# A change to a kernel

A Trainium2 kernel in raw Bass. Each change is traced through the code before it is run; then its result is given, and at the end why.

## The inputs

From the reference program:

~~~python
kernel_name = 'mk_adaln_ffn_d2_seqx_r4_790d44'
~~~

The reference program's inputs, by name, type and shape:

~~~text
x: float32 [4, 512, 512]
fside_BxSxS_0: float32 [4, 512, 512]
cond_512: float32 [4, 128]
L0_cond_w: float32 [512]
L0_cond_u: float32 [512]
L0_ffn_router_scale: float32 [512]
L0_ffn_gate_w: float32 [512, 8]
L0_ffn_gate_up: float32 [8, 512, 1024]
L0_ffn_down: float32 [8, 512, 512]
L0_ffn_per_expert_scale: float32 [8]
L1_cond_w: float32 [512]
L1_cond_u: float32 [512]
L1_ffn_Wg: float32 [512, 8]
L1_ffn_w1: float32 [8, 512, 2048]
L1_ffn_w2: float32 [8, 2048, 512]
~~~

## The kernel

This version passes the check below. Parts that the changes do not touch are left out, as marked.

~~~python
from contextlib import ExitStack
import numpy as np
import concourse.bass as bass
from concourse import mybir
F32 = mybir.dt.float32
F32R = mybir.dt.float32r
BF16 = mybir.dt.bfloat16
I32 = mybir.dt.int32
U32 = mybir.dt.uint32
ALU = mybir.AluOpType
ACT = mybir.ActivationFunctionType
AX = mybir.AxisListType
P = 128
B, T, D = 4, 512, 512
S = B * T
NT = S // P
KD = D // P
TB = T // P
E = 8
NQ = B * KD
F0 = 512
F1 = 2048
CAP = 640
NG = 40
NTAB = NG + 4
# ... lines 26 to 32 left out
NTX = CAP // P
# ... lines 34 to 38 left out
XRD = 2
# ... lines 40 to 43 left out
ROUTE = ((0, 0, NT), (1, 0, NT // 2), (1, NT // 2, NT))
def static_wait(eng, sem, value):
    if isinstance(value, int) and value <= 0:
        return
    eng.wait_ge(sem, value)
def adaln_moe_kernel(nc, x, fs_t, params, rowpar, gu, dn, wc, out):
    ctx = ExitStack()
    with ctx:
        def sb(name, shape, dt):
            return ctx.enter_context(nc.sbuf_tensor(name, shape, dt))
        def sem(name):
            return ctx.enter_context(nc.semaphore(name))
# ... lines 56 to 58 left out
        ratio_d = nc.dram_tensor("ratio_d", (NQ, P, TB, P), F32, kind="Internal").ap()
# ... lines 60 to 64 left out
        iota_t = sb("iota_t", [P, NTAB], F32)
# ... lines 66 to 74 left out
        prel = sb("prel", [P, 2, NT], F32)
        wpart = sb("wpart", [P, 3, 2, NT], BF16)
# ... lines 77 to 101 left out
        top = sb("top", [P, NT, E], F32)
# ... lines 103 to 111 left out
        ends = sb("ends", [P, E], F32)
        base = sb("base", [P, E], F32)
        eidf = sb("eidf", [P, NTAB], F32)
        eidi = sb("eidi", [P, NTAB], I32)
        chgi = sb("chgi", [P, NTAB], I32)
        vali = sb("vali", [P, NTAB], I32)
        moref = sb("moref", [P, 3, E + 1], F32)
        more = sb("more", [P, 3, E + 1], I32)
        slotf = sb("slotf", [P, 2, NT], F32)
        kept = sb("kept", [P, 2, NT], F32)
        wtok = sb("wtok", [P, 2, NT], F32)
# ... lines 123 to 127 left out
        def at(kb, name, shape, dt):
            nbytes = int(np.prod(shape[1:])) * (2 if dt == BF16 else 4)
            off = int(kb * 1024)
            assert arena0 + off + nbytes <= nc.sbuf_usable_end, (name, off + nbytes, nc.sbuf_usable_end - arena0)
            return nc.alloc_sbuf_tensor_at(name, shape, dt, offset=arena0 + off)
# ... lines 133 to 137 left out
        a_at = 72
        cA = {}
        for n, deep in (("kT", 2), ("e1", 2), ("e20", 2), ("e21", 2), ("ek", 2), ("ekv", 2), ("nb", 2), ("db", 2),
# ... lines 141 to 147 stand in the diff
        def place_of(w, n):
            return w[:, bass.ds(n, 1), :, :].rearrange("p o k f -> p (o k) f")
        wplace = cmp_m[:, :, :].rearrange("p e j -> p (e j)")[:, 0:NTAB].bitcast(I32)
# ... lines 151 to 157 left out
        rgu = [at(124 + 16 * i, f"rgu{i}", [P, KD, 2 * F0], F32) for i in range(2)]
        rdn = [at(156 + 8 * i, f"rdn{i}", [P, KD, D], F32) for i in range(2)]
        cD = {n: at(172 + 2 * i, "D_" + n, [P, T], F32)
# ... lines 161 to 167 stand in the diff
                    at(kb + 11, f"idxv{l}", [P, 2, NT, 2, NG], BF16), at(kb + 16, f"wtsv{l}", [P, 2, NT, 3, NG], BF16))
        ohlo, ohhi, idxv, wtsv = zip(tables(0, 0), tables(32, 1))
        XTh = at(64, "XTh", [P, 2, KD, CAP], F32R)
        XTl = at(84, "XTl", [P, 2, KD, CAP], F32R)
        hth = [at(112 + 3 * i, f"hth{i}", [P, W4 + WB], F32R) for i in range(2)]
        htl = [at(118 + 3 * i, f"htl{i}", [P, W4 + WB], F32R) for i in range(2)]
# ... lines 174 to 181 stand in the diff
            return w[p][:, KD * HC:].rearrange("p (s d) -> p s d", s=2)
        bank = [ctx.enter_context(nc.psum_tensor(f"bank{i}", [P, 512], F32)) for i in range(8)]
        dec = bank[7][:, 0:2 * B * KD].rearrange("p (l b c) -> p l b c", l=2, b=B)
        TR = [bank[0], bank[1]]
        HTB = [bank[2], bank[3]]
# ... lines 187 to 191 left out
        TXS = [bank[7], bank[6]]
        def quad(bk):
            return bk[:, :].rearrange("p (k f) -> p k f", k=4)
        s_par = sem("params_in")
        s_x = sem("x_in")
        s_zero = sem("zero_made")
# ... lines 198 to 203 stand in the diff
        s_vset = sem("vector_setup_steps")
        s_aset = sem("scalar_setup_steps")
# ... lines 206 to 218 left out
        s_ht, s_hte, s_lg = sem("h_turned"), sem("h_turned_copied"), sem("logits")
# ... lines 220 to 237 left out
        c_ekv, c_nf, c_nb, c_df, c_db = (sem("D_" + n) for n in ("ekv", "nf", "nb", "df", "db"))
        c_dd, c_dv, c_s1, c_s2, c_den = (sem("D_" + n) for n in ("dd", "dv", "s1", "s2", "den"))
        c_num, c_rat, c_tr, c_rt, c_out = (sem("D_" + n) for n in ("num", "rat", "tr", "rt", "ratio_stored"))
        e_x = [sem(f"E_x1_in{i}") for i in range(8)]
        e_r = [sem(f"E_ratio_in{i}") for i in range(8)]
        e_sg, e_h = sem("E_sigmoid"), sem("E_h")
        f_xg = [sem(f"F_rows_in{i}") for i in range(NTX)]
        f_w = [sem(f"F_weights_in{i}") for i in range(2)]
        f_wh1, f_wl1 = sem("F_w1_hi"), sem("F_w1_lo")
        f_wh2, f_wl2 = sem("F_w2_hi"), sem("F_w2_lo")
# ... lines 248 to 251 left out
        end_c = [sem(f"routing_ended{l}") for l in range(2)]
        end_d = sem("layer0_ended")
        end_f = sem("layer1_ended")
        def stage_ended(eng, s, of=5):
            eng.drain().then_inc(s, 1)
            eng.wait_ge(s, of)
        block = ctx.enter_context(nc.Block())
        @block.sync
        def _(sp):
# ... lines 261 to 286 left out
            sp.wait_ge(s_zero, 1)
            for l in range(2):
# ... lines 289 to 295 stand in the diff
                sp.dma_start(hbuf[0][bass.ds(b * T, T), :].rearrange("(j p) d -> p j d", p=P),
                             h_rows[:, bass.ds(b * TB, TB), :]).then_inc(s_hs[0], 16)
            def stage_a(b):
# ... lines 299 to 311 stand in the diff
                sp.wait_ge(s_euo[p], 16 * NQ // 2)
            sp.wait_ge(s_zout, 16 * NZ)
            sp.wait_ge(s_hs[0], 16 * B)
            stage_ended(sp, end_c[0])
            def load_gu(t, p):
                e = sp.value_load(eidi[0:1, bass.ds(t, 1)], min_val=0, max_val=E - 1)
                c = sp.value_load(chgi[0:1, bass.ds(t, 1)], min_val=0, max_val=1)
                static_wait(sp, d_lgu, t - 1)
# ... lines 320 to 322 left out
            def load_dn(t, p):
                e = sp.value_load(eidi[0:1, bass.ds(t, 1)], min_val=0, max_val=E - 1)
                c = sp.value_load(chgi[0:1, bass.ds(t, 1)], min_val=0, max_val=1)
                static_wait(sp, d_ldn, t - 1)
# ... lines 327 to 332 stand in the diff
            load_dn(1, 1)
            for n, src in (("kT", fs_t), ("ek", ek_d), ("e21", eu_d)):
                sp.dma_start(cD[n][:, :], src[0]).then_inc(c_in, 16)
# ... lines 336 to 338 left out
            def stage_d(i, more_chunks):
                for p in range(2):
                    if p == 1 and more_chunks:
                        sp.wait_ge(c_num, i + 1)
                        sp.wait_ge(c_db, i + 1)
                        for n, src in (("kT", fs_t), ("ek", ek_d), ("e21", eu_d)):
                            sp.dma_start(cD[n][:, :], src[i + 1]).then_inc(c_in, 16)
# ... lines 346 to 349 left out
            with sp.Fori(NQ - 1, NG // 2 - 1) as i:
                stage_d(i, False)
            for p in range(2):
# ... lines 353 to 365 stand in the diff
                sp.wait_ge(e_h, j + 1)
# ... lines 367 to 379 stand in the diff
            for p in range(2):
                sp.wait_ge(f_w[p], 16 * NGRP)
            stage_ended(sp, end_f)
            sp.wait_ge(f_yo, 16 * NG)
        @block.gpsimd
        def _(pl):
# ... lines 386 to 394 left out
            pl.wait_ge(s_const, 7)
# ... lines 396 to 399 left out
            g.tensor_copy(iota_t[:, :], iota_i[:, 0:NTAB]).then_inc(s_const, 1)
# ... lines 401 to 414 left out
            def stage_a(b, first):
                for ct in range(KD):
                    p, q = ct % 2, b * KD + ct
                    pl.wait_ge(s_dd, q + 1)
                    static_wait(pl, s_num, q - 1)
# ... lines 420 to 423 left out
                    pl.wait_ge(s_nb, q + 1)
                    g.tensor_tensor(cA["nf"][:, ct, :], cA["nf"][:, ct, :], cA["nb"][:, p, :], ALU.add)\
                     .then_inc(s_s1, 1)
                    pl.wait_ge(s_db, q + 1)
                    g.tensor_tensor(cA["df"][:, ct, :], cA["df"][:, ct, :], cA["db"][:, p, :], ALU.add)\
                     .then_inc(s_s2, 1)
                    pl.wait_ge(s_s2, q + 1)
# ... lines 431 to 433 left out
            with pl.Fori(1, B) as b:
                stage_a(b, False)
# ... lines 436 to 441 stand in the diff
                if t >= XRD:
                    pl.wait_ge(d_tx, t - XRD + 1)
                g.indirect_dma_start(xr[n][:, :], None, hbuf[0][:, :],
                                     bass.IndirectOffsetOnAxis(idx[0][:, t:t + 1], 0),
                                     bounds_check=HROWS - 1, oob_is_err=False).then_inc(d_xr[n], 16)
            def scatter_d(t):
                pl.wait_ge(d_ye, t + 1)
                if t >= 1:
                    pl.wait_ge(d_yo, 16 * t)
                g.indirect_dma_start(out[:, :], bass.IndirectOffsetOnAxis(idx[0][:, t:t + 1], 0), yb[t % 2][:, :], None,
                                     bounds_check=HROWS - 1, oob_is_err=True, compute_op=ALU.add).then_inc(d_yo, 16)
            for t in range(XRD):
                gather_d(t)
            def lo_dn(t, p):
                c = pl.value_load(chgi[0:1, bass.ds(t, 1)], min_val=0, max_val=1)
                pl.wait_ge(d_hdn, t + 1)
                static_wait(pl, d_ldn, t)
# ... lines 459 to 489 stand in the diff
            scatter_d(NG - 2)
# ... lines 491 to 498 stand in the diff
                        pl.wait_ge(f_tx, NTX * (e - 1) + j + 1)
                    g.indirect_dma_start(xg[j][:, :], None, hbuf[1][:, :],
                                         bass.IndirectOffsetOnAxis(idx[1][:, NTX * e + j:NTX * e + j + 1], 0),
                                         bounds_check=HROWS - 1, oob_is_err=False).then_inc(f_xg[j], 16)
            def scatter_f(e, j):
                t = NTX * e + j
                static_wait(pl, f_yo, 16 * t)
# ... lines 506 to 518 stand in the diff
                if g4 == 0 and e + 1 < E:
                    gather_f(e + 1)
                added = range(4 * g4, min(4 * g4 + 4, NTX)) if e >= 1 else ()
# ... lines 522 to 538 left out
            pl.wait_ge(f_yo, 16 * NG)
            stage_ended(pl, end_f)
        @block.scalar
        def _(act):
# ... lines 543 to 548 left out
            act.wait_ge(s_aset, 3)
            s.activation(dcy[:, :, :], ew[:, :, :], ACT.Exp, scale=-1.0).then_inc(s_aset, 1)
# ... lines 551 to 557 stand in the diff
                     .then_inc(s_sq, 1)
            def exps(b, ct):
                p, q = ct % 2, b * KD + ct
                act.wait_ge(s_kin[p], 16 * (2 * b + ct // 2 + 1))
                static_wait(act, s_ekv, q - 1)
                s.activation(cA["e1"][:, p, :], cA["kT"][:, p, :], ACT.Exp).then_inc(s_e1, 1)
                static_wait(act, s_dd, q - 1)
                s.activation(cA["e20"][:, p, :], cA["kT"][:, p, :], ACT.Exp,
                             bias=u_col[0][:, ct:ct + 1]).then_inc(s_e20, 1)
                static_wait(act, s_euo[p], 16 * (2 * b + ct // 2))
                s.activation(cA["e21"][:, p, :], cA["kT"][:, p, :], ACT.Exp,
                             bias=u_col[1][:, ct:ct + 1]).then_inc(s_e21, 1)
            def first_inverse(q, n):
                act.wait_ge(s_dm, q + 1)
                s.activation(cA["r0"][:, n, :], cA["dd"][:, n, :], ACT.Ln).then_inc(s_ln, 1)
# ... lines 573 to 578 stand in the diff
                    if not isinstance(b, int) or q >= 2:
# ... lines 580 to 582 left out
                    if isinstance(b, int) and q == 3:
                        act.wait_ge(s_x, 16 * B)
# ... lines 585 to 587 left out
            stage_a(0)
# ... lines 589 to 594 stand in the diff
                route_tile(0, j, j)
            def softmax(n):
# ... lines 597 to 607 stand in the diff
                static_wait(act, d_gu, t - 1)
                static_wait(act, d_hgu, t)
                s.activation(tick[0:1, 1:2], tick[0:1, 0:1], ACT.Copy)
# ... lines 611 to 613 left out
                s.activation(tick[0:1, 2:3], tick[0:1, 0:1], ACT.Copy).then_inc(d_hgu, 1)
            def hi_dn(t, p, n_in):
                c = act.value_load(chgi[0:1, bass.ds(t, 1)], min_val=0, max_val=1)
                act.wait_ge(d_rdn[p], 16 * n_in)
                static_wait(act, d_dn, t - 1)
                static_wait(act, d_hdn, t)
# ... lines 620 to 623 left out
                s.activation(tick[0:1, 4:5], tick[0:1, 0:1], ACT.Copy).then_inc(d_hdn, 1)
            def hi_x(t, p):
                act.wait_ge(d_tx, t + 1)
                s.activation(xth[p][:, :, :], quad(TX), ACT.Copy).then_inc(d_xh, 1)
# ... lines 628 to 637 left out
            def stage_d(i, first, turn, nxt=True):
                for p in range(2):
# ... lines 640 to 649 left out
                    if p == 0 and turn:
                        act.wait_ge(c_tr, i - 1)
                        s.activation(rtb[:, :, :], quad(TRD), ACT.Copy).then_inc(c_rt, 1)
                        act.wait_ge(c_rt, i - 1)
                        act.dma_start(ratio_d[i - 2], rtb[:, :, :]).then_inc(c_out, 16)
                    hi_dn(t + 1, 1 - p, i + 1 + p)
                    if p == 1 and turn:
                        act.wait_ge(c_out, 16 * (i - 1))
# ... lines 658 to 665 left out
            for j in range(NT):
                act.wait_ge(e_x[j % 8], 16 * (j // 8 + 1))
                if j >= 2:
                    act.wait_ge(e_h, j - 1)
                s.activation(sgx[j % 2][:, :], xin[j % 8][:, :], ACT.Sigmoid).then_inc(e_sg, 1)
                if j >= 1:
                    route_tile(1, j - 1, j - 1)
# ... lines 673 to 695 stand in the diff
            for G in range(NGRP):
# ... lines 697 to 714 left out
                if g == 3:
                    act.wait_ge(f_y, 4 * G + 4)
                    static_wait(act, f_yo, 16 * NTX * e)
                    for j in range(NTX):
                        s.activation(yo[j][:, :], bank[j][:, :], ACT.Copy,
                                     scale=wts[1][:, NTX * e + j:NTX * e + j + 1]).then_inc(f_ye, 1)
            stage_ended(act, end_f)
        @block.tensor
        def _(pe):
# ... lines 724 to 728 left out
            def turn_h(l, j):
                static_wait(pe, s_hte, NT * l + j - 1)
                turn_rows(HTB[j % 2], lambda k: h_rows[:, j, k * P:(k + 1) * P]).then_inc(s_ht, 1)
            def logits(l, j):
                pe.wait_ge(s_hte, NT * l + j + 1)
# ... lines 734 to 740 stand in the diff
            pe.wait_ge(s_vset, 15)
            for q in range(NQ + 8):
                if 7 <= q < NT + 7:
                    pe.wait_ge(s_h, (q - 7) // TB * KD + KD)
                    turn_h(0, q - 7)
                if 2 <= q < NQ + 2:
                    pe.wait_ge(s_rat, q - 1)
                    static_wait(pe, s_h, q - 3)
# ... lines 749 to 751 left out
            def ranks(n):
                l, j0, j1 = ROUTE[n]
# ... lines 754 to 765 left out
            def slot_tokens(n):
                l, j0, j1 = ROUTE[n]
                for k in range(2):
                    pe.wait_ge(s_oh, 2 * n + k + 1)
                    for j in range(j0, j1):
                        last = m.matmul(IDXB[l], ohlo[l][:, k, j, :],
                                        idxv[l][:, k, j, :, :].rearrange("p n g -> p (n g)"),
                                        start=(j0 == 0 and k == 0 and j == 0), stop=(j1 == NT and k == 1 and j == NT - 1),
# ... lines 774 to 792 stand in the diff
                turn_rows(TX, lambda k: xr[n][:, k * P:(k + 1) * P]).then_inc(d_tx, 1)
# ... lines 794 to 817 left out
            def down(t, p, some, n):
                pe.wait_ge(d_al, t + 1)
                pe.wait_ge(d_ldn, t + 1)
# ... lines 821 to 826 stand in the diff
                even = row_tile(t)
# ... lines 828 to 832 left out
                if turn:
                    pe.wait_ge(c_rat, i - 1)
                    turn_rows(TRD, lambda j: cD["rat"][:, j * P:(j + 1) * P]).then_inc(c_tr, 1)
# ... lines 836 to 848 left out
            for j in range(NT + 1):
# ... lines 850 to 853 left out
                    logits(1, j - 1)
# ... lines 855 to 864 stand in the diff
                turn_rows(txb, lambda k: xg[n][:, k * P:(k + 1) * P]).then_inc(f_tx, 1)
            def hidden1(f, sub, wp, xp, four, five, not_four):
# ... lines 867 to 873 left out
                with pe.If(five):
                    static_wait(pe, f_hl, 2 * f)
                    part(1, W3, WB)
                static_wait(pe, f_hl, 2 * f - 1)
# ... lines 878 to 898 left out
            def row_counts(e):
                return [pe.value_load(more[0:1, n, bass.ds(e, 1)], min_val=0, max_val=1) for n in range(3)]
            for st in range(NTX):
# ... lines 902 to 907 stand in the diff
                for q in range(4):
# ... lines 909 to 917 left out
                    if ahead and after:
                        pe.wait_ge(f_xl, NTX * (e + 2))
# ... lines 920 to 924 left out
                    if q == 0:
                        pe.wait_ge(f_wl2, 2 * G + 1)
                    if q == 2:
                        pe.wait_ge(f_wl2, 2 * G + 2)
# ... lines 929 to 937 left out
        def _(dve):
# ... lines 939 to 955 left out
            def scan(dst, src, d, reverse):
                st = slice(None, None, -1) if reverse else slice(None)
# ... lines 958 to 978 left out
                v.tensor_tensor(cA["nf"][:, ct, :], cA["nf"][:, ct, :], cA["dv"][:, ct % 2, :], ALU.add)\
# ... lines 980 to 985 left out
                v.tensor_tensor(cA["nf"][:, ct, :], cA["nf"][:, ct, :], cA["r0"][:, ct, :], ALU.mult).then_inc(s_a, 1)
# ... lines 987 to 1021 left out
            def link(ins):
                steps[0] += 1
                ins.then_inc(s_vr, 1)
                dve.wait_ge(s_vr, steps[0])
            def over_e(a):
                return a.unsqueeze(2).to_broadcast([P, a.shape[1], E])
            def choose(n):
                l, j0, j1 = ROUTE[n]
                js, nj = slice(j0, j1), j1 - j0
# ... lines 1031 to 1057 left out
                v.tensor_tensor(msk[:, js, :], oh[:, 0, js, :], oh[:, 1, js, :], ALU.add).then_inc(s_mk, 1)
            def place(n):
                l, j0, j1 = ROUTE[n]
                js = slice(j0, j1)
                dve.wait_ge(s_rk, n + 1)
                rank = RK[:, j0 * E:j1 * E].rearrange("p (j e) -> p j e", e=E)
                if l == 0:
# ... lines 1065 to 1071 left out
                    link(v.tensor_tensor(pos[:, :, :], rank, base[:, :].unsqueeze(1).to_broadcast([P, NT, E]), ALU.add))
                    link(v.tensor_tensor(cmp_t[:, :, :], ends[:, :].unsqueeze(1).to_broadcast([P, NTAB, E]),
                                         iota_t[:, :].unsqueeze(2).to_broadcast([P, NTAB, E]), ALU.is_le))
# ... lines 1075 to 1090 stand in the diff
                    link(v.memset(moref[:, :, :], 0.0))
                    for n in range(2):
                        last = v.tensor_scalar(moref[:, n, 0:E], TOT[:, 0:E], float(LIM[n]), None, ALU.is_gt)
# ... lines 1094 to 1100 stand in the diff
                link(v.tensor_reduce(slotf[:, :, js], tmp8[:, :, js, :], AX.X, ALU.add))
                if l == 1:
                    link(v.tensor_scalar(kept[:, :, js], slotf[:, :, js], float(CAP), None, ALU.is_lt))
# ... lines 1104 to 1110 left out
            def one_hots(n):
                l, j0, j1 = ROUTE[n]
                js, nj = slice(j0, j1), j1 - j0
# ... lines 1114 to 1123 left out
                for k in range(2):
# ... lines 1125 to 1129 left out
                    v.tensor_tensor(ohlo[l][:, k, js, :], lof[:, k, js].unsqueeze(2).to_broadcast([P, nj, P]),
                                    iota_c[:, :].unsqueeze(1).to_broadcast([P, nj, P]), ALU.is_equal)\
                     .then_inc(s_oh, 1)
            def tokens_of_slots(l):
# ... lines 1134 to 1140 stand in the diff
                    link(v.reciprocal(wsum[:, :], wsum[:, :]))
                    pes = rowp[:, B * P:B * P + E].unsqueeze(1).to_broadcast([P, NT, E])
                    for k in range(2):
                        last = v.tensor_tensor(tmp8[:, k, :, :], oh[:, k, :, :], pes, ALU.mult)
                    link(last)
                    link(v.tensor_reduce(pesk[:, :, :], tmp8[:, :, :, :], AX.X, ALU.add))
                    for k in range(2):
                        last = v.tensor_tensor(wtok[:, k, :], top[:, :, k], wsum[:, :], ALU.mult)
                    link(last)
# ... lines 1150 to 1176 stand in the diff
                if half == 0:
                    dve.wait_ge(d_hgu, t + 1)
                static_wait(dve, d_lgu, t)
# ... lines 1180 to 1190 left out
            def terms(q):
                dve.wait_ge(c_in, 48 * (q + 1))
                v.tensor_tensor(cD["df"][:, :], cD["ek"][:, :], cD["kT"][:, :], ALU.mult).then_inc(c_ekv, 1)
                static_wait(dve, c_dm, q)
                v.scalar_tensor_tensor(cD["dd"][:, :], cD["e21"][:, :], E30, cD["ek"][:, :],
                                       ALU.min, ALU.subtract).then_inc(c_dd, 1)
# ... lines 1197 to 1202 left out
            def scans_den(q):
                d = dec[:, 1, :, :].rearrange("p b c -> p (b c)")[:, bass.ds(q, 1)]
                dve.wait_ge(c_nb, q + 1)
                scan(cD["df"], cD["ek"], d, False).then_inc(c_df, 1)
                scan(cD["db"], cD["ek"], d, True).then_inc(c_db, 1)
            def num(q):
                dve.wait_ge(c_s1, q + 1)
                static_wait(dve, c_rat, q)
                v.tensor_tensor(cD["num"][:, :], cD["nf"][:, :], cD["e21"][:, :], ALU.add).then_inc(c_num, 1)
            def bound(q):
                dve.wait_ge(c_den, q + 1)
                v.tensor_scalar(cD["inv"][:, :], cD["dd"][:, :], 1e-8, None, ALU.max).then_inc(c_dm, 1)
            def inverse(q):
                dve.wait_ge(c_dm, q + 1)
                v.reciprocal(cD["inv"][:, :], cD["inv"][:, :]).then_inc(c_inv, 1)
            def ratio1(q):
                dve.wait_ge(c_inv, q + 1)
                static_wait(dve, c_tr, q)
                v.scalar_tensor_tensor(cD["rat"][:, :], cD["num"][:, :], -1.0, cD["inv"][:, :],
                                       ALU.mult, ALU.mult).then_inc(c_rat, 1)
# ... lines 1223 to 1228 stand in the diff
                    t = 2 * i + p
                    if p == 0 or nxt:
                        lo_x(t + 1, 1 - p)
                    dve.wait_ge(d_gelu, t + 1)
                    v.tensor_tensor(ga[:, :], ga[:, :], UP[:, :], ALU.mult).then_inc(d_act, 1)
# ... lines 1234 to 1258 left out
            def h1(j):
                dve.wait_ge(e_sg, j + 1)
                dve.wait_ge(e_r[j % 8], 16 * (j // 8 + 1))
                v.scalar_tensor_tensor(h_rows[:, j, :], sgx[j % 2][:, :], gsc[:, j // TB:j // TB + 1],
                                       rin[j % 8][:, :], ALU.mult, ALU.mult).then_inc(e_h, 1)
            for j in range(NT):
                h1(j)
# ... lines 1266 to 1279 stand in the diff
                                ALU.subtract).then_inc(f_xl, 1)
            def lo_h(f, p):
                for h, (c, n) in enumerate(PART):
# ... lines 1283 to 1293 stand in the diff
                for q in range(4):
                    f = 4 * G + q
# ... lines 1296 to 1302 left out
                if g == 3 and e + 1 < E:
                    for j in range(NTX):
                        dve.wait_ge(f_ye, NTX * e + j + 1)
# ... lines 1306 to 1339 left out
~~~

## The check

Each version is built for the chip and then run in the instruction-level simulator with its race detector on. The run must end, and the outputs must be finite and agree with the reference within bounds. A version can fail by a data race, a semaphore race, a deadlock, NaN or inf, wrong values, a read of memory that it has not written, or a refusal by the build. The simulator fills memory that was never written with NaN and refuses most reads of bytes that still belong to an earlier tile.

## Change 1, to the kernel above

~~~diff
--- before.py
+++ after.py
@@ -141,7 +141,7 @@
                         ("dv", 2), ("rat", 2), ("nf", 4), ("df", 4), ("dd", 4), ("r0", 4)):
             cA[n] = at(a_at, "A_" + n, [P, deep, T], F32)
             a_at += 2 * deep
-        hT = at(a_at, "hT", [P, 2, KD, P], F32)
+        hT = [at(a_at, "hT0", [P, 2, KD, P], F32), at(104, "hT1", [P, 2, KD, P], F32)]
         sqj = at(a_at + 4, "sqj", [P, D], F32)
         wgu = at(0, "wgu", [P, 4, KD, 2 * F0], F32R)
         wdn = at(64, "wdn", [P, 4, KD, D], F32R)
@@ -161,7 +161,7 @@
               for i, n in enumerate(("kT", "ek", "e21", "nf", "nb", "df", "db", "dd", "num", "inv", "rat"))}
         rtb = at(110, "rtb", [P, TB, P], F32)
         xin = [at(64 + 2 * i, f"xin{i}", [P, D], F32) for i in range(8)]
-        rin = [at(80 + 2 * i, f"rin{i}", [P, D], F32) for i in range(8)]
+        rin = [at(172 + 2 * i, f"rin{i}", [P, D], F32) for i in range(8)]
         sgx = [at(100 + 2 * i, f"sgx{i}", [P, D], F32) for i in range(2)]
         def tables(kb, l):
             return (at(kb, f"ohlo{l}", [P, 2, NT, P], BF16), at(kb + 8, f"ohhi{l}", [P, 2, NT, NG], BF16),
@@ -174,8 +174,8 @@
         xg = [at(2 * i, f"xg{i}", [P, D], F32) for i in range(NTX)]
         yo = [at(128 + 2 * i, f"yo{i}", [P, D], F32) for i in range(5)]
         wrw = [at(144 + 8 * i, f"wrw{i}", [P, 2048], F32) for i in range(2)]
-        wch = [at(160 + 8 * i, f"wch{i}", [P, 2048], F32R) for i in range(2)]
-        wcl = [at(176 + 8 * i, f"wcl{i}", [P, 2048], F32R) for i in range(2)]
+        wch = [at(kb, f"wch{i}", [P, 2048], F32R) for i, kb in enumerate((160, 12))]
+        wcl = [at(kb, f"wcl{i}", [P, 2048], F32R) for i, kb in enumerate((56, 176))]
         def w1c(w, p):
             return w[p][:, 0:KD * HC].rearrange("p (k f) -> p k f", k=KD)
         def w2c(w, p):
@@ -198,6 +198,7 @@
         s_zout = sem("zero_filled")
         s_xo = sem("x_to_out")
         s_hs = [sem(f"h_stored{i}") for i in range(2)]
+        s_tab, s_more = sem("tile_tables"), sem("row_counts")
         s_oh, s_idxp, s_idx = sem("slot_one_hots"), sem("slot_tokens_summed"), sem("slot_tokens")
         s_wv, s_wtp, s_wt = sem("weight_terms"), sem("slot_weights_summed"), sem("slot_weights")
         s_const = sem("pool_constants")
@@ -289,7 +290,7 @@
                 sp.dma_start(hbuf[l][S:HROWS, :], zero[:, :]).then_inc(s_zout, 16)
             sp.dma_start(out[S:HROWS, :], zero[:, :]).then_inc(s_zout, 16)
             def copy_x(b):
-                sp.dma_start(out[b * T:(b + 1) * T, :], x[b * TB:(b + 1) * TB].rearrange("j p d -> (j p) d"))\
+                sp.dma_start(out[bass.ds(b * T, T), :], x[bass.ds(b * TB, TB)].rearrange("j p d -> (j p) d"))\
                   .then_inc(s_xo, 16)
             def store_h(b):
                 sp.wait_ge(s_h, (b + 1) * KD)
@@ -299,13 +300,13 @@
                 for ct in range(KD):
                     load_k(b, ct)
                     store_e(b if ct >= 2 else b - 1, (ct + 2) % KD)
+                copy_x(b - 1)
                 store_h(b - 1)
             with sp.Fori(1, B) as b:
                 stage_a(b)
             store_e(B - 1, 2)
             store_e(B - 1, 3)
-            for b in range(B):
-                copy_x(b)
+            copy_x(B - 1)
             store_h(B - 1)
             for p in range(2):
                 sp.wait_ge(s_eko[p], 16 * NQ // 2)
@@ -327,6 +328,7 @@
                 sp.dma_start(rdn[p][:, :, :].rearrange("p k f -> p (k f)"),
                              dn[bass.ds(e, 1)].rearrange("o p f -> (o p) f"), cond=c,
                              bounds_check="skip_entire_dma").then_inc(d_rdn[p], 16)
+            sp.wait_ge(s_tab, 5)
             load_gu(0, 0)
             load_dn(0, 0)
             load_gu(1, 1)
@@ -353,13 +355,19 @@
                 sp.wait_ge(d_rgu[p], 16 * (NG // 2 + 1))
                 sp.wait_ge(d_rdn[p], 16 * (NG // 2 + 1 - p))
             sp.wait_ge(s_xo, 16 * B)
+            def load_ratio(j):
+                b0 = j // TB * KD
+                sp.dma_start(rin[j % 8][:, :].rearrange("p (c f) -> p c f", c=KD),
+                             ratio_d[b0:b0 + KD, :, j % TB, :].rearrange("c p f -> p c f")).then_inc(e_r[j % 8], 16)
+            sp.wait_ge(c_out, 16 * NQ)
+            for j in range(8):
+                load_ratio(j)
             stage_ended(sp, end_d)
             def load_x1(j):
-                n = j % 8
-                sp.dma_start(xin[n][:, :], out[j * P:(j + 1) * P, :]).then_inc(e_x[n], 16)
-                b0 = j // TB * KD
-                sp.dma_start(rin[n][:, :].rearrange("p (c f) -> p c f", c=KD),
-                             ratio_d[b0:b0 + KD, :, j % TB, :].rearrange("c p f -> p c f")).then_inc(e_r[n], 16)
+                sp.dma_start(xin[j % 8][:, :], out[j * P:(j + 1) * P, :]).then_inc(e_x[j % 8], 16)
+            def load_w(c, src, p):
+                static_wait(sp, f_wl2, c - 1)
+                sp.dma_start(wrw[p][:, :], wc[src]).then_inc(f_w[p], 16)
             for j in range(8):
                 load_x1(j)
             for j in range(NT):
@@ -367,13 +375,13 @@
                 sp.dma_start(hbuf[1][j * P:(j + 1) * P, :], h_rows[:, j, :]).then_inc(s_hs[1], 16)
                 if j + 8 < NT:
                     load_x1(j + 8)
+                    load_ratio(j + 8)
+                if j == NT - 8:
+                    load_w(0, 0, 0)
+                if j == NT - 6:
+                    load_w(1, 1, 1)
             sp.wait_ge(s_hs[1], 16 * NT)
             stage_ended(sp, end_c[1])
-            def load_w(c, src, p):
-                static_wait(sp, f_wl2, c - 1)
-                sp.dma_start(wrw[p][:, :], wc[src]).then_inc(f_w[p], 16)
-            load_w(0, 0, 0)
-            load_w(1, 1, 1)
             with sp.Fori(0, NGRP - 1) as G:
                 for p in range(2):
                     load_w(2 * G + 2 + p, 2 * G + 2 + p, p)
@@ -436,6 +444,7 @@
             inverse_check(NQ - 2, 2)
             inverse_check(NQ - 1, 3)
             stage_ended(pl, end_c[0])
+            pl.wait_ge(s_tab, 5)
             pl.wait_ge(s_idx, 1)
             def gather_d(t):
                 n = t % XRD
@@ -459,31 +468,32 @@
                 carry_wait(7)
                 with pl.If(c):
                     n = pl.value_load(wplace[0:1, bass.ds(t, 1)], min_val=0, max_val=2)
-                    g.tensor_tensor(place_of(wdn, n + 1), rdn[p][:, :, :], place_of(wdn, n).bitcast(F32), ALU.subtract)
+                    for k in range(KD):
+                        g.tensor_tensor(place_of(wdn, n + 1)[:, k, :], rdn[p][:, k, :],
+                                        place_of(wdn, n)[:, k, :].bitcast(F32), ALU.subtract)
                 g.tensor_copy(tick[0:1, 8:9], tick[0:1, 0:1]).then_inc(d_ldn, 1)
             lo_dn(0, 0)
-            gather_d(XRD)
             def stage_d(i, cond):
+                if i >= 1:
+                    scatter_d(2 * i - 2)
+                if 2 * i + 2 < NG:
+                    gather_d(2 * i + 2)
+                lo_dn(2 * i + 1, 1)
                 if cond:
                     pl.wait_ge(c_dd, i + 1)
                     g.tensor_tensor(cD["e21"][:, :], cD["dd"][:, :], cD["kT"][:, :], ALU.mult).then_inc(c_dv, 1)
-                    pl.wait_ge(c_nb, i + 1)
-                    g.tensor_tensor(cD["nf"][:, :], cD["nf"][:, :], cD["nb"][:, :], ALU.add).then_inc(c_s1, 1)
-                lo_dn(2 * i + 1, 1)
                 if i >= 1:
-                    scatter_d(2 * i - 2)
+                    scatter_d(2 * i - 1)
                 if 2 * i + 3 < NG:
                     gather_d(2 * i + 3)
                 if cond:
+                    pl.wait_ge(c_nb, i + 1)
+                    g.tensor_tensor(cD["nf"][:, :], cD["nf"][:, :], cD["nb"][:, :], ALU.add).then_inc(c_s1, 1)
                     pl.wait_ge(c_db, i + 1)
                     g.tensor_tensor(cD["df"][:, :], cD["df"][:, :], cD["db"][:, :], ALU.add).then_inc(c_s2, 1)
                     pl.wait_ge(c_s2, i + 1)
                     g.tensor_tensor(cD["dd"][:, :], cD["df"][:, :], cD["dd"][:, :], ALU.add).then_inc(c_den, 1)
                 lo_dn(2 * i + 2, 0)
-                if i >= 1:
-                    scatter_d(2 * i - 1)
-                if 2 * i + 4 < NG:
-                    gather_d(2 * i + 4)
             pl.wait_ge(s_xo, 16 * B)
             for i in range(NG // 2):
                 stage_d(i, i < NQ)
@@ -491,8 +501,6 @@
             scatter_d(NG - 1)
             pl.wait_ge(d_yo, 16 * NG)
             stage_ended(pl, end_d)
-            stage_ended(pl, end_c[1])
-            pl.wait_ge(s_idx, 2)
             def gather_f(e):
                 for j in range(NTX):
                     if e >= 1:
@@ -506,13 +514,15 @@
                 pl.wait_ge(f_ye, t + 1)
                 g.indirect_dma_start(out[:, :], bass.IndirectOffsetOnAxis(idx[1][:, t:t + 1], 0), yo[j][:, :], None,
                                      bounds_check=HROWS - 1, oob_is_err=True, compute_op=ALU.add).then_inc(f_yo, 16)
-            gather_f(0)
             def lo_w(half_of, wh_sem, wl_sem, c, p):
                 pl.wait_ge(wh_sem, c + 1)
                 g.tensor_tensor(half_of(wcl, p), half_of(wrw, p), half_of(wch, p).bitcast(F32), ALU.subtract)\
                  .then_inc(wl_sem, 1)
             lo_w(w1c, f_wh1, f_wl1, 0, 0)
             lo_w(w2c, f_wh2, f_wl2, 0, 0)
+            stage_ended(pl, end_c[1])
+            pl.wait_ge(s_idx, 2)
+            gather_f(0)
             lo_w(w1c, f_wh1, f_wl1, 1, 1)
             for G in range(NGRP):
                 e, g4 = divmod(G, NGRP // E)
@@ -551,7 +561,7 @@
             def route_tile(l, j, n):
                 p = n % 2
                 act.wait_ge(s_ht, NT * l + j + 1)
-                s.activation(hT[:, p, :, :], quad(HTB[p]), ACT.Copy).then_inc(s_hte, 1)
+                s.activation(hT[l][:, p, :, :], quad(HTB[p]), ACT.Copy).then_inc(s_hte, 1)
                 if l == 0:
                     static_wait(act, s_sq, j)
                     s.activation(sqj[:, :], h_rows[:, j, :], ACT.Square, accum_out=ssq[:, bass.ds(j, 1)])\
@@ -573,6 +583,7 @@
                 act.wait_ge(s_ln, q + 1)
                 s.activation(cA["r0"][:, n, :], cA["r0"][:, n, :], ACT.Exp, scale=-1.0).then_inc(s_r0, 1)
             def stage_a(b):
+                s.preload_act_table_set("natural_log_exp_and_others")
                 for ct in range(KD):
                     q = b * KD + ct
                     exps(b, ct)
@@ -589,6 +600,7 @@
             stage_a(1)
             with act.Fori(2, B) as b:
                 stage_a(b)
+            s.preload_act_table_set("natural_log_exp_and_others")
             first_inverse(NQ - 2, 2)
             first_inverse(NQ - 1, 3)
             for j in range(NQ - 7, NT):
@@ -597,11 +609,11 @@
                 l, j0, j1 = ROUTE[n]
                 act.wait_ge(s_lx, n + 1)
                 s.activation(ex[:, j0:j1, :], lgs[:, j0:j1, :], ACT.Exp).then_inc(s_ex, 1)
-                if j1 == NT:
-                    stage_ended(act, end_c[l])
+            stage_ended(act, end_c[0])
             act.wait_ge(s_ms, 1)
             s.activation(rms[:, :], rstd[:, :], ACT.Sqrt).then_inc(s_rms, 1)
             softmax(0)
+            act.wait_ge(s_tab, 5)
             def hi_gu(t, p, n_in):
                 c = act.value_load(chgi[0:1, bass.ds(t, 1)], min_val=0, max_val=1)
                 act.wait_ge(d_rgu[p], 16 * n_in)
@@ -673,23 +685,24 @@
                 if j == ROUTE_A:
                     softmax(1)
             route_tile(1, NT - 1, NT - 1)
+            def hi_w(half_of, wh_sem, c, p, n_in):
+                act.wait_ge(f_w[p], 16 * n_in)
+                s.activation(half_of(wch, p), half_of(wrw, p), ACT.Copy).then_inc(wh_sem, 1)
+            hi_w(w1c, f_wh1, 0, 0, 1)
             softmax(2)
+            hi_w(w2c, f_wh2, 0, 0, 1)
+            stage_ended(act, end_c[1])
             def hi_xg(st, par_next, cols, txb):
                 act.wait_ge(f_tx, st + 1)
                 s.activation(XTh[:, par_next, :, cols], quad(txb), ACT.Copy).then_inc(f_xh, 1)
-            def hi_w(half_of, wh_sem, c, p, n_in):
-                act.wait_ge(f_w[p], 16 * n_in)
-                s.activation(half_of(wch, p), half_of(wrw, p), ACT.Copy).then_inc(wh_sem, 1)
             def hi_h(f, p):
                 act.wait_ge(f_h, f + 1)
                 for h, (c, n) in enumerate(PART):
                     if h == 1:
                         static_wait(act, f_hl, 2 * f)
                     s.activation(hth[p][:, c:c + n], HB[h][:, 0:n], ACT.Relu).then_inc(f_hh, 1)
-            hi_w(w1c, f_wh1, 0, 0, 1)
             for st in range(NTX):
                 hi_xg(st, 0, slice(st * P, (st + 1) * P), TXS[st % 2])
-            hi_w(w2c, f_wh2, 0, 0, 1)
             hi_w(w1c, f_wh1, 1, 1, 1)
             act.wait_ge(s_wt, 2)
             hi_h(0, 0)
@@ -734,7 +747,7 @@
                 w = gate0s if l == 0 else gate[1]
                 LG = LGS[0 if l == 0 else 1 if j < NT // 2 else 2]
                 for k in range(KD):
-                    last = m.matmul(LG[:, j * E:(j + 1) * E], hT[:, j % 2, k, :], w[:, k, :],
+                    last = m.matmul(LG[:, j * E:(j + 1) * E], hT[l][:, j % 2, k, :], w[:, k, :],
                                     start=(k == 0), stop=(k == KD - 1))
                 last.then_inc(s_lg, 1)
             pe.wait_ge(s_const, 17)
@@ -774,19 +787,20 @@
                                         skip_group_check=True)
                 if j1 == NT:
                     last.then_inc(s_idxp, 1)
-            def slot_weights(l):
+            def slot_weights(n):
+                l, j0, j1 = ROUTE[n]
                 for k in range(2):
-                    pe.wait_ge(s_wv, 2 * l + k + 1)
-                    for j in range(NT):
+                    pe.wait_ge(s_wv, 2 * n + k + 1)
+                    for j in range(j0, j1):
                         last = m.matmul(WTSB[l], ohlo[l][:, k, j, :],
                                         wtsv[l][:, k, j, :, :].rearrange("p n g -> p (n g)"),
-                                        start=(k == 0 and j == 0), stop=(k == 1 and j == NT - 1),
+                                        start=(j0 == 0 and k == 0 and j == 0), stop=(j1 == NT and k == 1 and j == NT - 1),
                                         skip_group_check=True)
-                last.then_inc(s_wtp, 1)
+                if j1 == NT:
+                    last.then_inc(s_wtp, 1)
+            stage_ended(pe, end_c[0])
             ranks(0)
             slot_tokens(0)
-            stage_ended(pe, end_c[0])
-            slot_weights(0)
             def turn_x(t, n, n_in):
                 pe.wait_ge(d_xr[n], 16 * n_in)
                 static_wait(pe, d_xl, t)
@@ -821,6 +835,8 @@
                 static_wait(pe, d_ye, t)
                 if_rows(some, products(p, ath, atl, place_of(wdn, n), place_of(wdn, n + 1), (YD,), D), 1, d_dn)
             turn_x(0, 0, 1)
+            slot_weights(0)
+            pe.wait_ge(s_tab, 5)
             def stage_d(i, first, turn, nxt=True):
                 t = 2 * i
                 turn_x(t + 1, 1, i + 1)
@@ -855,10 +871,11 @@
                 if j == ROUTE_B - 2:
                     ranks(1)
             slot_tokens(1)
+            slot_weights(1)
+            stage_ended(pe, end_c[1])
             ranks(2)
             slot_tokens(2)
-            stage_ended(pe, end_c[1])
-            slot_weights(1)
+            slot_weights(2)
             def turn_xg(st, n, n_in, txb, before):
                 pe.wait_ge(f_xg[n], 16 * n_in)
                 static_wait(pe, f_xl, before)
@@ -902,6 +919,7 @@
                 turn_xg(st, st, 1, TXS[st % 2], st - 1)
             pe.wait_ge(f_xl, NTX)
             pe.wait_ge(f_wl1, 1)
+            pe.wait_ge(s_more, 1)
             hidden1(0, 0, 0, 0, *row_counts(0))
             def stage_f(e, g, last, now, after):
                 G, ep = 4 * e + g, e % 2
@@ -1075,16 +1093,17 @@
                     link(v.tensor_reduce(eidf[:, :], cmp_t[:, :, :], AX.X, ALU.add))
                     sign = cmp_t[:, :, 0:3]
                     link(v.tensor_scalar(eidf[:, :], eidf[:, :], float(E - 1), None, ALU.min))
-                    v.tensor_copy(eidi[:, :], eidf[:, :])
+                    v.tensor_copy(eidi[:, :], eidf[:, :]).then_inc(s_tab, 1)
                     link(v.memset(chgi[:, :], 1))
-                    v.tensor_tensor(chgi[:, 1:NG], eidf[:, 1:NG], eidf[:, 0:NG - 1], ALU.not_equal)
+                    v.tensor_tensor(chgi[:, 1:NG], eidf[:, 1:NG], eidf[:, 0:NG - 1], ALU.not_equal).then_inc(s_tab, 1)
                     link(v.memset(sign[:, :, :], 0.0))
                     link(v.tensor_tensor(sign[:, 1:NG, 0], eidf[:, 1:NG], eidf[:, 0:NG - 1], ALU.not_equal))
                     link(v.tensor_scalar(sign[:, :, 0], sign[:, :, 0], -2.0, 1.0, ALU.mult, ALU.add))
                     link(v.tensor_tensor_scan(sign[:, :, 2], sign[:, :, 0], sign[:, :, 1], 1.0, ALU.mult, ALU.add))
-                    v.tensor_scalar(wplace, sign[:, :, 2], 1.0, None, ALU.add)
-                    v.tensor_tensor(vali[:, :], iota_t[:, :], ends[:, E - 1:E].to_broadcast([P, NTAB]), ALU.is_lt)
-                    link(v.memset(chgi[:, NG:NTAB], 0))
+                    v.tensor_scalar(wplace, sign[:, :, 2], 1.0, None, ALU.add).then_inc(s_tab, 1)
+                    v.tensor_tensor(vali[:, :], iota_t[:, :], ends[:, E - 1:E].to_broadcast([P, NTAB]), ALU.is_lt)\
+                     .then_inc(s_tab, 1)
+                    v.memset(chgi[:, NG:NTAB], 0).then_inc(s_tab, 1)
                 else:
                     link(v.tensor_copy(pos[:, js, :], rank))
                 if l == 1 and j1 == NT:
@@ -1094,7 +1113,7 @@
                     link(last)
                     link(v.tensor_tensor(moref[:, 0, :], moref[:, 0, :], moref[:, 1, :], ALU.subtract))
                     link(v.tensor_scalar(moref[:, 2, :], moref[:, 0, :], -1.0, 1.0, ALU.mult, ALU.add))
-                    link(v.tensor_copy(more[:, :, :], moref[:, :, :]))
+                    v.tensor_copy(more[:, :, :], moref[:, :, :]).then_inc(s_more, 1)
                 for k in range(2):
                     last = v.tensor_tensor(tmp8[:, k, js, :], oh[:, k, js, :], pos[:, js, :], ALU.mult)
                 link(last)
@@ -1134,7 +1153,9 @@
                 dve.wait_ge(s_idxp, l + 1)
                 link(v.tensor_scalar(wts[l][:, :], IDXB[l][:, 0:NG], float(P), padrow[:, 0:1], ALU.mult, ALU.add))
                 v.tensor_tensor(idx[l][:, :], wts[l][:, :], IDXB[l][:, NG:2 * NG], ALU.add).then_inc(s_idx, 1)
-            def weights_of_slots(l):
+            def weight_parts(n):
+                l, j0, j1 = ROUTE[n]
+                js = slice(j0, j1)
                 if l == 0:
                     link(v.tensor_tensor(wsum[:, :], top[:, :, 0], top[:, :, 1], ALU.add))
                     link(v.tensor_scalar(wsum[:, :], wsum[:, :], 1e-12, None, ALU.max))
@@ -1150,27 +1171,32 @@
                     link(v.tensor_tensor(wtok[:, :, :], wtok[:, :, :], pesk[:, :, :], ALU.mult))
                 else:
                     for k in range(2):
-                        last = v.tensor_tensor(wtok[:, k, :], top[:, :, k], kept[:, k, :], ALU.mult)
+                        last = v.tensor_copy(wtok[:, k, js], top[:, js, k])
                     link(last)
-                link(v.tensor_copy(wpart[:, 0, :, :], wtok[:, :, :]))
-                link(v.tensor_tensor(prel[:, :, :], wtok[:, :, :], wpart[:, 0, :, :], ALU.subtract))
-                link(v.tensor_copy(wpart[:, 1, :, :], prel[:, :, :]))
-                link(v.tensor_tensor(wpart[:, 2, :, :], prel[:, :, :], wpart[:, 1, :, :], ALU.subtract))
+                link(v.tensor_copy(wpart[:, 0, :, js], wtok[:, :, js]))
+                link(v.tensor_tensor(wtok[:, :, js], wtok[:, :, js], wpart[:, 0, :, js], ALU.subtract))
+                link(v.tensor_copy(wpart[:, 1, :, js], wtok[:, :, js]))
+                link(v.tensor_tensor(wpart[:, 2, :, js], wtok[:, :, js], wpart[:, 1, :, js], ALU.subtract))
+            def weight_terms(n):
+                l, j0, j1 = ROUTE[n]
+                js, nj = slice(j0, j1), j1 - j0
                 for k in range(2):
-                    for n in range(3):
-                        last = v.tensor_tensor(wtsv[l][:, k, :, n, :], ohhi[l][:, k, :, :],
-                                               wpart[:, n, k, :].unsqueeze(2).to_broadcast([P, NT, NG]), ALU.mult)
+                    for i in range(3):
+                        last = v.tensor_tensor(wtsv[l][:, k, js, i, :], ohhi[l][:, k, js, :],
+                                               wpart[:, i, k, js].unsqueeze(2).to_broadcast([P, nj, NG]), ALU.mult)
                     last.then_inc(s_wv, 1)
+            def weights_of_slots(l):
                 dve.wait_ge(s_wtp, l + 1)
                 link(v.tensor_copy(wts[l][:, :], WTSB[l][:, 0:NG]))
                 link(v.tensor_tensor(wts[l][:, :], wts[l][:, :], WTSB[l][:, NG:2 * NG], ALU.add))
                 v.tensor_tensor(wts[l][:, :], wts[l][:, :], WTSB[l][:, 2 * NG:3 * NG], ALU.add).then_inc(s_wt, 1)
+            stage_ended(dve, end_c[0])
             choose(0)
+            weight_parts(0)
             place(0)
             one_hots(0)
             tokens_of_slots(0)
-            stage_ended(dve, end_c[0])
-            weights_of_slots(0)
+            weight_terms(0)
             def lo_gu(t, p, half):
                 c = dve.value_load(chgi[0:1, bass.ds(t, 1)], min_val=0, max_val=1)
                 ks = slice(half * KD // 2, (half + 1) * KD // 2)
@@ -1223,6 +1249,7 @@
             lo_gu(0, 0, 0)
             lo_gu(0, 0, 1)
             lo_x(0, 0)
+            weights_of_slots(0)
             lo_gu(1, 1, 0)
             def stage_d(i, cond, fin, nxt=True):
                 for p in range(2):
@@ -1266,14 +1293,17 @@
                 if j == ROUTE_A:
                     choose(1)
                 if j == ROUTE_B:
+                    weight_parts(1)
                     place(1)
                     one_hots(1)
+                    weight_terms(1)
+            stage_ended(dve, end_c[1])
             choose(2)
+            weight_parts(2)
             place(2)
             one_hots(2)
             tokens_of_slots(1)
-            stage_ended(dve, end_c[1])
-            weights_of_slots(1)
+            weight_terms(2)
             def lo_xg(st, par_next, cols, txb):
                 dve.wait_ge(f_xh, st + 1)
                 v.tensor_tensor(XTl[:, par_next, :, cols], quad(txb), XTh[:, par_next, :, cols].bitcast(F32),
@@ -1283,11 +1313,12 @@
                     dve.wait_ge(f_hh, 2 * f + h + 1)
                     v.scalar_tensor_tensor(htl[p][:, c:c + n], HB[h][:, 0:n], 0.0, hth[p][:, c:c + n].bitcast(F32),
                                            ALU.max, ALU.subtract).then_inc(f_hl, 1)
+            for st in range(NTX):
+                lo_xg(st, 0, slice(st * P, (st + 1) * P), TXS[st % 2])
+            weights_of_slots(1)
             dve.wait_ge(s_wt, 2)
             for j in range(5):
                 v.memset(bank[j][:, :], 0.0).then_inc(f_yz, 1)
-            for st in range(NTX):
-                lo_xg(st, 0, slice(st * P, (st + 1) * P), TXS[st % 2])
             lo_h(0, 0)
             for G in range(NGRP):
                 e, g = divmod(G, 4)
~~~

### Trace

**1. Hunks, in order.**
- `hT` becomes two buffers, `hT0` at `a_at` and `hT1` at 104.
- `rin` moves to 172..188. `wch` becomes 160 and 12. `wcl` becomes 56 and 176.
- New semaphores `s_tab` and `s_more` appear.
- SP: `copy_x` moves into the loop. It gains a wait on `s_tab`. `load_ratio` is split out and its first eight calls run before `end_d`. `load_w(0)` and `load_w(1)` move into the store loop.
- Pool: it waits `s_tab`, `lo_dn` is split over k, and gathers and scatters are reordered. Two `lo_w` calls now precede `stage_ended(pl, end_c[1])`.
- ACT: two table preloads are added. `end_c[0]` is joined before `softmax(0)`. `hi_w` on w1c, `softmax(2)` and `hi_w` on w2c now all precede `stage_ended(act, end_c[1])`.
- PE: `end_c[0]` precedes `ranks(0)`. `slot_weights` runs per route part. `end_c[1]` precedes `ranks(2)`. It waits `s_more`.
- DVE: table writes increment `s_tab` and `more` increments `s_more`. Weights are split into `weight_parts` and `weight_terms`. `end_c[0]` precedes `choose(0)` and `end_c[1]` precedes `choose(2)`.

**2. Arena.** The ten depth-2 names take 40 KiB and the four depth-4 names take 32 KiB, so `a_at` = 72 + 72 = 144. `hT0` is 144..148. `hT1` is 104..108, between `sgx` (100..104) and `rtb` (110..112). Tables of layer 1 span 32..55.5, so `wcl[0]` at 56..64 misses them. `wch[1]` at 12..20 lies above `xg` (0..10) and over the layer 0 tables, which are dead by then. No overlap appears here.

**3. Does the early `load_ratio` overwrite live cD tiles?** `rin` at 172..188 covers the first eight cD tiles, kT to dd. SP first executes `sp.wait_ge(c_out, 16 * NQ)`. The last ratio is downstream of every term of the last chunk, so the cD reads are over. The reloads `load_ratio(j + 8)` follow `sp.wait_ge(e_h, j + 1)`, which frees slot j % 8. This closes.

**4. `s_tab`.** Five increments are printed: `eidi`, `chgi[1:NG]`, `wplace`, `vali`, and the `chgi` tail memset. The waits ask for 5. The initial `chgi` memset is linked before the later writes. SP, Pool, ACT and PE all wait 5 before their register loads. DVE later waits on `s_vr` for links issued after these instructions, and its queue is strict FIFO. The count is met.

**5. Does `slot_weights(0)` still precede overwrites of `ohlo[0]` (0..8)?** `turn_x(0, 0, 1)` now comes first on PE, so `d_tx` = 1 no longer covers it. The scan starts at 1.0, so `wplace[0]` = 2 and tile 0 uses places 2 and 3 (32..64). Place 0 is written at the first change of expert. For t ≥ 2, `static_wait(act, d_gu, t - 1)` puts that after PE's gate work, hence after `slot_weights(0)`. That wait leaves open only a change at t = 1 (such as expert 0 with 1 to 128 assignments). ACT's order there is left out, so this stays a data-dependent risk.

**6. PSUM.** The banks of `IDXB`, `WTSB`, `RK` and `HB` are left out. The accumulation of `slot_weights(1)` now opens while the `slot_tokens` group is still unfinished. In a shared bank, its start would clear the other group's bits. The printed lines do not decide this.

**7. Dropping `kept` from layer 1 weights.** The weight is now a plain copy of `top`. Whether dropped tokens are masked inside the one-hots is in omitted lines, so this is undecided.

**8. The join on `end_c[0]`.** `stage_ended` drains, increments, then waits for 5. ACT joins and then runs `softmax(0)`, which waits `s_lx` ≥ 1. DVE joins and then runs `choose(0)`. PE joins and then runs `ranks(0)`. SP and Pool join with nothing pending on those. Every arrival is independent of the work behind the join, so this join completes.

**9. The join on `end_c[1]`: is each arrival independent of what follows another's?**
- SP waits `s_hs[1]` ≥ 16·NT, fed by its own stores after `e_h`. It then joins.
- PE runs `slot_weights(1)`, fed by `weight_terms(1)` in the DVE loop. It then joins before `ranks(2)`.
- DVE finishes the loop over `h1`, with `choose(1)` and the part 1 work inside it. It then executes `stage_ended(dve, end_c[1])`, and only afterwards `choose(2)`.
- ACT runs `route_tile(1, NT - 1, NT - 1)`, `hi_w(w1c, f_wh1, 0, 0, 1)`, `softmax(2)`, `hi_w(w2c, f_wh2, 0, 0, 1)`, and then `stage_ended(act, end_c[1])`.
- Pool runs `lo_w(w2c, f_wh2, f_wl2, 0, 0)`, which waits `f_wh2` ≥ 1, and then joins.

**10. Who feeds `softmax(2)`?** It begins with `act.wait_ge(s_lx, n + 1)`, that is `s_lx` ≥ 3, and then takes Exp of `lgs[:, 8:16]`. The increment line lies in an omitted part, so the candidates are worked through.
- SP's and Pool's printed sequences between `end_d` and `end_c[1]` contain no step on `lgs`.
- PE cannot write SBUF.
- ACT waits for the value itself.
- That leaves DVE, where logits are taken up by `choose(n)`. The calls pair with the softmaxes: `choose(1)` and `softmax(1)` both stand at `j == ROUTE_A`, and both were index 0 in layer 0.

The third increment therefore belongs to `choose(2)`. An earlier source would need the logits of tiles 8..15, but `choose(1)` is given only `ROUTE[1]` = tiles 0..7.

**11. Values at the stop.** `s_lx` = 2 after `choose(0)` and `choose(1)`. ACT is held at `s_lx` ≥ 3. DVE has incremented `end_c[1]` and waits for 5. Pool is held at `f_wh2` ≥ 1, because ACT's `hi_w(w2c)` stands behind `softmax(2)`. SP and PE have arrived. `end_c[1]` stands at 3. ACT needs DVE past the join, and DVE needs ACT and Pool in it. The old text placed DVE's join after `choose(2)`, `place(2)` and `tokens_of_slots(1)`, so the third `s_lx` came before it.

**12. Could ACT's join be reached another way?** Inside `softmax`, the old `if j1 == NT: stage_ended(...)` is removed. ACT's only join on `end_c[1]` is the one behind `hi_w(w2c)`. No timeout or branch bypasses it.

**13. Weighing.** The cycle at `end_c[1]` depends on neither data nor timing. The expert change at t = 1 in step 5 is conditional, and steps 6 and 7 rest on unseen lines. A fault on `WTSB[0]` would come earlier, but nothing printed establishes one. The forecast is a hang at the layer 1 routing join, with ACT in `softmax(2)` and DVE in `stage_ended`.

Verdict before the run: it deadlocks (chance of passing: 5 in 100).

### Result

The version deadlocked.

~~~text
DeadlockException: Deadlock detected!
simulate(): machine quiescent with 8 timeline(s) still parked — deadlock:
  Core 0: PL waits for ACT, ACT waits for DVE, DVE waits for PL.
  The program has branches, so an instruction said to be still to come may never run.
  Core 0: PL is stuck at I-4840 (TensorTensor, kernel.py:519): F_w2_hi (Sem226) is 0 and must be >= 1. ACT I-6755 (Activation, kernel.py:690) would add 1, but comes 1 instruction after I-6753, where ACT is stuck; 63 more instructions would add to it.
  Core 0: ACT is stuck at I-6753 (Activation, kernel.py:611): router_shifted (Sem158) is 2 and must be >= 3. DVE I-18968 (TensorTensor, kernel.py:1060) would add 1, but comes 3 instructions after I-18963, where DVE is stuck.
  Core 0: DVE is stuck at I-18963 (EventSemaphore, just before kernel.py:1058): routing_ended1 (Sem239) is 3 and must be >= 5. PL I-4841 (Drain, just before kernel.py:508) would add 1, but comes 1 instruction after I-4840, where PL is stuck; 1 more instruction would add to it.
  Core 0: PE is stuck at I-10876 (EventSemaphore, just before kernel.py:768): routing_ended1 (Sem239) is 3 and must be >= 5. PL I-4841 (Drain, just before kernel.py:508) would add 1, but comes 1 instruction after I-4840, where PL is stuck; 1 more instruction would add to it.
  Core 0: SP is stuck at I-905 (RegisterMove, just after kernel.py:375): routing_ended1 (Sem239) is 3 and must be >= 5. PL I-4841 (Drain, just before kernel.py:508) would add 1, but comes 1 inst
~~~

## Trying a fix

Steps 9 to 11 found this fault: ACT at router_shifted 2 of 3, DVE at routing_ended1 3 of 5, PL at F_w2_hi 0 of 1. ACT must convert w2c, join, then run `softmax(2)`; this keeps DVE's early join. The SP line is cut.

~~~diff
--- before.py
+++ after.py
@@ -690,7 +690,7 @@
                 s.activation(half_of(wch, p), half_of(wrw, p), ACT.Copy).then_inc(wh_sem, 1)
             hi_w(w1c, f_wh1, 0, 0, 1)
-            softmax(2)
             hi_w(w2c, f_wh2, 0, 0, 1)
             stage_ended(act, end_c[1])
+            softmax(2)
             def hi_xg(st, par_next, cols, txb):
                 act.wait_ge(f_tx, st + 1)
~~~

Both `hi_w` calls need only the chunk that SP loads at j = 8, so Pool and ACT reach the join and `end_c[1]` gets its five. `choose(2)` then feeds `softmax(2)`, which touches no arena tile. No count or space changes. The remaining risk lies behind the join: banks shared by `WTSB[1]` and later matmuls, now that `weights_of_slots(1)` follows `lo_xg`, and the dropped `kept` factor. A pass is more likely than not. Chance of passing: 77 in 100.

The patched version passed the check.

The run confirms that the patch cures the cycle and that nothing behind the join fails the check; it was not run on a chip. It gives up running the part 2 Exp ahead of ACT's join and the w2c conversion. "ACT must convert w2c" is too strong: Pool could join before its w2c `lo_w`, with ACT joining before `softmax(2)`. "touches no arena tile" guesses at the left-out places of `ex` and `lgs`.

## Why change 1 failed

The rule that decides the case comes from the code and the message: no arrival at a join may depend on work behind another engine's join. `stage_ended` makes each of five engines wait for all five arrivals. Before the change, DVE joined after `choose(2)`, ACT joined inside `softmax` after its Exp, and Pool joined before any layer 1 weight work. A chip would hang too, since the Trainium skill's page on debugging hangs names unsatisfiable semaphore waits as a cause.

The trace in hindsight. The forecast was right, and steps 9 to 11 decided it. Step 10 inferred the unprinted increment of `s_lx`; I-18968, three instructions past DVE's stop, confirms that it follows the join. Step 2's "No overlap appears here" misses that `wcl[1]`, moved to 176..184, lies inside `rin` at 172..188. No race follows: Pool first writes `wcl[1]` behind its join on `end_c[1]`, and DVE joins after its last `h1`. Steps 5, 6 and 7 rested on left-out lines. The patched version keeps that code, so its pass shows no such fault in the simulator for these inputs; an expert change at t = 1 was not run as far as the output shows, and nothing about those steps is settled for the chip.

To carry over. When a change moves a join of several engines, list for every engine each wait in front of its arrival and find the instruction that feeds it; none may stand, directly or through a third engine, behind another engine's wait for the same join.
